# Gathered token fusion, multi-head attention and routed feed-forward over 128 sequences

A Trainium2 kernel in raw Bass, and a series of changes to it. Each change is traced through the code, then its result is given.

The kernel takes 128 sequences of 128 tokens in 32 groups of four: it gathers table rows, fuses and normalizes them, runs four-head attention, then a feed-forward block whose output is weighted by routed coefficients. Each engine runs its own `step(i, odd, half)` through `pipeline`, with the steps at both ends unrolled and, at the default `ahead`, steps 4 to 29 in a two-step `Fori`; in one step the engines work on groups i + 3 down to i - 2. The eight PSUM banks are shared in time: `bank[4]` holds the transposes, half of K and the values in turn, while banks 1 to 3 alternate between Q, K, scores and transposed scores. All order between engines comes from semaphores: `wait` counts per group, and `ends` waits only where the group index is a Python integer, so inside the loop other waits carry that order.

## The inputs

The reference program's inputs, by name, type and shape:

~~~text
x: int32 [128, 128]
L0_tok_emb_table: float32 [25001, 64]
L0_tok_geo_table: float32 [25001, 64]
L0_tok_visit_table: float32 [25001, 24]
L0_tok_w_item: float32 [64, 64]
L0_tok_b_item: float32 [64]
L0_tok_w_geo: float32 [64, 64]
L0_tok_b_geo: float32 [64]
L0_tok_w_visit: float32 [24, 64]
L0_tok_b_visit: float32 [64]
L0_tok_w_fuse: float32 [192, 64]
L0_tok_b_fuse: float32 [64]
L0_tok_ln_gamma: float32 [64]
L0_tok_ln_beta: float32 [64]
L0_attn_Wq: float32 [64, 64]
L0_attn_bq: float32 [64]
L0_attn_Wk: float32 [64, 64]
L0_attn_bk: float32 [64]
L0_attn_Wv: float32 [64, 64]
L0_attn_bv: float32 [64]
L0_attn_Wo: float32 [64, 64]
L0_attn_bo: float32 [64]
L0_ffn_attention_mask: float32 [8, 1, 1, 1024]
L0_ffn_wr: float32 [64, 1]
L0_ffn_br: float32 [1]
L0_ffn_w1: float32 [64, 256]
L0_ffn_b1: float32 [256]
L0_ffn_w2: float32 [256, 64]
L0_ffn_b2: float32 [64]
~~~

## The kernel

This version passes the check below. Parts that the changes do not touch are left out, as marked.

~~~python
from contextlib import ExitStack
import concourse.bass as bass
from concourse import mybir
F32 = mybir.dt.float32
F32R = mybir.dt.float32r
BF16 = mybir.dt.bfloat16
I32 = mybir.dt.int32
ALU = mybir.AluOpType
ACT = mybir.ActivationFunctionType
AX = mybir.AxisListType.X
P = 128
D = 64
VD = 24
FEAT = 2 * D + VD
HEADS = 4
HD = D // HEADS
HID = 4 * D
GB = 4
NG = P // GB
GT = GB * P
KEEP = P // 2 - 1
LN_EPS = 1e-5
SCALE = HD ** -0.5
LOWEST = -3.0e38
FIRST = 4
TAIL = P - GB * 4
PARTS = ((0, TAIL), (TAIL, P))
DVE_SUMS = ((0, 16), (16, 8), (24, 16), (40, 8), (48, 8), (56, 8), (TAIL, 8), (P - GB, GB))
POOL_SUMS = ((64, 8), (72, 8), (80, 8), (88, 8), (96, 8), (104, 8), (TAIL + 8, 4))
ACT_SCALES = (2, 5)
STORES = "DPDDPDDPPPDPDPD"
SPLIT_ROUNDS = 4
_COLS = [
# ... lines 34 to 43 left out
PACKED = _at
def build(nc, ids, table, packed, out):
    with ExitStack() as ctx:
        def sb(name, shape, dt=F32):
            return ctx.enter_context(nc.sbuf_tensor(name, shape, dt))
        def sem(name):
            return ctx.enter_context(nc.semaphore(name))
# ... lines 51 to 63 left out
        R = sb("R", [P, P, D])
        Y = sb("Y", [P, P, D])
        W = sb("W", [P, P])
        idx = [sb(f"idx{p}", [P, GB], I32) for p in range(2)]
        G = [sb(f"G{p}", [P, GB, FEAT]) for p in range(2)]
# ... lines 69 to 90 left out
        V = [sb(f"V{p}", [P, GB, HEADS, HD + 1]) for p in range(2)]
# ... lines 92 to 111 left out
        psum = ctx.enter_context(nc.psum_tensor("psum", [P, 8, 512], F32))
# ... lines 113 to 122 left out
        S = {n: sem(n) for n in (
# ... lines 124 to 142 left out
        passed = sem("passed")
        def wait(eng, name, per, g, k=None, alone=False):
            k = per if k is None else k
            if type(g) is int:
                if g < 0:
                    return
                if g >= NG:
                    g, k = NG - 1, per
            eng.wait_ge(S[name], g * per + k)
            if alone and type(g) is not int:
                eng.sem_inc(passed, 1)
        def ends(eng, name, per, g, k=None, alone=False):
            if type(g) is int:
                wait(eng, name, per, g, k, alone)
        def on(g):
            return type(g) is not int or 0 <= g < NG
        def of(tile, g):
            return tile[:, bass.ds(g * GB, GB)]
        def pipeline(eng, step, ahead=2):
            turns = (NG - ahead - FIRST) // 2
            for i in range(-2, FIRST):
                step(i, i % 2, i // 2)
            with eng.Fori(0, turns) as t:
                for odd in range(2):
                    step(t * 2 + (FIRST + odd), odd, t + FIRST // 2)
            for i in range(FIRST + 2 * turns, NG + 2):
                step(i, i % 2, i // 2)
        def late(i):
            return type(i) is int and i >= NG
        def ffn_bank(d):
            return 1 if late(d + 1) else 6
        Q_BANKS, K_BANKS = (1, 2), (3, 4)
        def two_banks(banks, part=0):
            first, last = banks
            return psum[:, first:last + 1, part * 2 * P:(part + 1) * 2 * P]
        def by_row(tile):
            return tile.rearrange("p (r n) -> p r n", r=2)
        def slot(s):
            at = s % 2 * 2 + s // 2
            return slice(at * P, (at + 1) * P), at
        def wo_bank(e):
            return bank[3] if late(e + 1) else bank[6]
        block = ctx.enter_context(nc.Block())
        @block.sync
        def _(sp):
            sp.dma_start(ids_sb[:, :], ids).then_inc(ids_in, 16)
            sp.dma_start(wt[:, :], packed).then_inc(consts_in, 16)
            sp.wait_ge(zeros_ready, 4)
            sp.wait_ge(bd_zeros_ready, 1)
            def step(i, odd, half):
                b, c = i + 1, i
                if on(c):
                    wait(sp, "max_t_ready", 1, c)
                    wait(sp, "st_ready", GB, c - 1)
                    sp.dma_start(max_row[0:1, :, :].rearrange("p b (h q) -> p (b h) q", h=HEADS
                                                              ).bitcast(F32),
                                 max_t[:, :].bitcast(F32)).then_inc(S["max_row_in"], 16)
                if on(b):
                    wait(sp, "kh_ready", 1, b)
                    wait(sp, "s_ready", GB, b - 1)
                    for h in range(HEADS):
                        rows = slice(32 * h, 32 * h + 32)
                        sp.dma_start(k_bd[rows, :, h, :].bitcast(F32),
                                     k_hi[1 - odd][rows, :].rearrange("p (b k) -> p b k", b=GB
                                                                      ).bitcast(F32)
                                     ).then_inc(S["k_bd_in"], 16)
                    wait(sp, "st_ready", GB, b - 2)
                    for pair in range(2):
                        rows = slice(64 * pair, 64 * pair + 64)
                        sp.dma_start(k_pair[1 - odd][0:64, pair, :].bitcast(F32),
                                     k_hi[1 - odd][rows, :].bitcast(F32)
                                     ).then_inc(k_pair_in[1 - odd], 16)
                    wait(sp, "qs_ready", 1, b)
                    for h in range(HEADS):
                        rows = slice(32 * h, 32 * h + 32)
                        for part in range(2):
                            to = slice(64 * part + 32 * (h % 2), 64 * part + 32 * (h % 2) + 32)
                            sp.dma_start(q_bd[1 - odd][to, :, h // 2, h % 2, :].bitcast(F32),
                                         q_s[rows, :].rearrange("p (b q) -> p b q", b=GB
                                                                ).bitcast(F32)
                                         ).then_inc(q_bd_in[1 - odd], 16)
                    wait(sp, "kl_ready", 1, b)
                    for pair in range(2):
                        rows = slice(64 * pair, 64 * pair + 64)
                        sp.dma_start(k_pair[1 - odd][64:P, pair, :].bitcast(F32),
                                     k_lo[1 - odd][rows, :].bitcast(F32)
                                     ).then_inc(k_pair_in[1 - odd], 16)
            pipeline(sp, step)
            def store(first, count):
                sp.dma_start(out[first:first + count, :, :].rearrange("b t d -> t b d"),
                             R[:, first:first + count, :]).then_inc(stored, 16)
            n_dve = n_pool = 0
            for who in STORES:
# ... lines 236 to 245 left out
        def _(pool):
            def fetch(g, par):
                pool.tensor_copy(idx[par][:, :], of(idx_all, g)).then_inc(S["idx_ready"], 1)
                wait(pool, "idx_ready", 1, g, alone=True)
                wait(pool, "gt_ready", 1, g - 2, alone=True)
                wait(pool, "gv_ready", 1, g - 2, alone=True)
                wait(pool, "u_ready", 1, g - 2, alone=True)
                for b in range(GB):
                    pool.indirect_dma_start(
                        G[par][:, b, :], None, table,
                        bass.IndirectOffsetOnAxis(ap=idx[par][:, b:b + 1], axis=0),
                    ).then_inc(gathered[par], 16)
            def rstd(mv, rs, src, dst, g):
                wait(pool, src, 1, g, alone=True)
                pool.tensor_scalar(rs[:, :], mv[:, :, 1], LN_EPS, None, ALU.add
                                   ).then_inc(S[dst], 1)
                wait(pool, dst, 2, g, 1, alone=True)
                pool.tensor_tensor(rs[:, :], rs[:, :], minus_half[:, :], ALU.pow
                                   ).then_inc(S[dst], 1)
            def visit(g, par, g_half):
                pool.wait_ge(gathered[par], g_half * 64 + 64)
                wait(pool, "vt_ready", 1, g - 1, alone=True)
                pool.tensor_copy(gv[:, :, :], G[par][:, :, 2 * D:FEAT]).then_inc(S["gv_ready"], 1)
            pool.wait_ge(ids_ready, 2)
# ... lines 270 to 281 left out
            def add_routed(n):
                first, count = POOL_SUMS[n]
                part = slice(first, first + count)
                pool.tensor_tensor(Y[:, part, :], Y[:, part, :],
                                   coef[:, part].unsqueeze(2).to_broadcast([P, count, D]),
                                   ALU.mult).then_inc(pool_scaled, 1)
                pool.wait_ge(pool_scaled, n + 1)
                pool.tensor_tensor(R[:, part, :], R[:, part, :], Y[:, part, :], ALU.add
                                   ).then_inc(pool_summed, 1)
            def step(i, odd, half):
                a, d, nxt = i + 2, i - 2, i + 3
                if on(d):
                    rstd(mv3, rs3, "mv3_ready", "rs3_ready", d)
                if on(nxt):
                    fetch(nxt, 1 - odd)
                if on(d):
                    wait(pool, "x3_ready", 1, d, alone=True)
                    wait(pool, "w_ready", 1, d - 1, alone=True)
                    pool.tensor_tensor(xw[:, :, :], x3[:, :, :],
                                       w["wr"].unsqueeze(1).to_broadcast([P, GB, D]), ALU.mult
                                       ).then_inc(S["xw_ready"], 1)
                    pool.tensor_tensor(of(R, d), of(R, d), x3[:, :, :], ALU.add
                                       ).then_inc(S["r_ready"], 1)
                if on(a):
                    wait(pool, "h1_ready", 1, a - 1, alone=True)
                    pool.tensor_tensor(
                        u0[:, :, :], of(valid, a).unsqueeze(2).to_broadcast([P, GB, D]),
                        b_tenth[:, :].unsqueeze(1).to_broadcast([P, GB, D]), ALU.mult
                    ).then_inc(S["u0_ready"], 1)
                    wait(pool, "u0_ready", 1, a, alone=True)
                    pool.tensor_tensor(u[:, :, :], u0[:, :, :], G[odd][:, :, 0:D], ALU.add
                                       ).then_inc(S["u_ready"], 1)
                if on(nxt):
                    visit(nxt, 1 - odd, half + 1 + odd)
                if on(a):
                    rstd(mv1, rs1, "mv1_ready", "rs1_ready", a)
                    wait(pool, "rs1_ready", 2, a, alone=True)
                    pool.tensor_tensor(rs1[:, :], rs1[:, :], of(valid, a), ALU.mult
                                       ).then_inc(S["rm1_ready"], 1)
                if on(a):
                    rstd(mv2, rs2, "mv2_ready", "rs2_ready", a)
                if type(i) is int and i >= NG - 1:
                    pool.wait_ge(coef_ready, 1)
                    wait(pool, "y_ready", 1, TAIL // GB - 1)
                    last = len(POOL_SUMS) - 1
                    for n in (range(2, last) if i > NG else (i - NG + 1,)):
                        add_routed(n)
# ... lines 329 to 333 left out
        def _(act):
            def scale_routed(n):
                act.wait_ge(coef_ready, 1)
                wait(act, "y_ready", 1, TAIL // GB - 1)
                first, count = DVE_SUMS[n]
                for q in range(first, first + count):
                    last = act.activation(Y[:, q, :], Y[:, q, :], ACT.Copy, scale=coef[:, q:q + 1])
                last.then_inc(act_scaled, 1)
            act.wait_ge(consts_ready, 1)
            act.wait_ge(zeros_ready, 3)
            def attention_out(e):
                wait(act, "ot_ready", 1, e)
                ends(act, "wo_ready", 1, e - 1)
                act.activation(o_t[:, :], bank[5][:, 0:GT // 2].bitcast(BF16), ACT.Copy
                               ).then_inc(S["o_t_ready"], 1)
            def step(i, odd, half):
# ... lines 350 to 362 left out
                if on(a):
                    wait(act, "fu_ready", 1, a)
                    ends(act, "ft_ready", 1, a - 1)
                    act.activation(fused[:, :], bank[6][:, 0:2 * P], ACT.Gelu, bias=w["b_fu"]
                                   ).then_inc(S["fused_ready"], 1)
                if on(b):
                    wait(act, "xt_ready", 1, b)
                    ends(act, "v_ready", 1, b - 1)
                    act.activation(x2t[:, :], bank[4][:, 0:2 * P], ACT.Copy).then_inc(S["x2t_ready"], 1)
                if on(c):
                    wait(act, "mt_ready", 1, c)
                    ends(act, "max_row_in", 16, c - 1)
                    act.activation(max_t[:, :], bank[0][0:GB * HEADS, 0:P], ACT.Copy
                                   ).then_inc(S["max_t_ready"], 1)
                if on(b):
                    wait(act, "q_ready", 2, b)
                    ends(act, "qs_ready", 1, b - 1)
                    act.activation(by_row(q_mask[:, :]).bitcast(F32R), two_banks(Q_BANKS),
                                   ACT.Identity, bias=bq_lo[:, :], scale=w["lo_row"]
                                   ).then_inc(S["qm_ready"], 1)
                if late(i):
                    scale_routed(ACT_SCALES[i - NG])
                if on(d):
                    wait(act, "x3t_ready", 1, d)
                    act.activation(x3t[:, :], bank[ffn_bank(d) + 1][:, 0:2 * P], ACT.Copy
                                   ).then_inc(S["x3t_out"], 1)
                if on(e) and late(i):
                    attention_out(e)
                if on(b):
                    wait(act, "k_ready", 2, b)
                    if on(b - 2):
                        act.wait_ge(k_pair_in[1 - odd], (half + odd) * 64)
                    ends(act, "k_bd_in", 64, b - 2)
                    act.activation(by_row(k_hi[1 - odd][:, :]), two_banks(K_BANKS), ACT.Identity,
                                   bias=w["b_k"]).then_inc(S["kh_ready"], 1)
                if on(d):
                    ends(act, "f2_ready", 1, d - 1)
                    for m in range(2):
                        wait(act, "f1_ready", 4, d)
                        act.activation(by_row(hid[:, m, :]), two_banks((ffn_bank(d), ffn_bank(d) + 1), m),
                                       ACT.Gelu_apprx_tanh, bias=w["b_1"][:, m:m + 1]
                                       ).then_inc(S["hid_ready"], 1)
                for s in range(GB):
                    if on(c):
                        ends(act, "pv_ready", 1, c - 1)
                        wait(act, "st_ready", GB, c, s + 1)
                        act.activation(prob[:, s, :, :].rearrange("p h q -> p (h q)"),
                                       bank[s][:, :], ACT.Exp, scale=SCALE
                                       ).then_inc(S["prob_ready"], 1)
                    if s == 0 and on(e) and not late(i):
                        attention_out(e)
            pipeline(act, step)
        @block.vector
        def _(dve):
            dve.wait_ge(ids_in, 16)
# ... lines 418 to 426 left out
            dve.tensor_scalar(b_tenth[:, :], w["beta"], 0.1, None, ALU.mult)
            dve.tensor_tensor(bq_lo[:, :], w["b_q"], w["lo_row"], ALU.mult).then_inc(vector_step, 1)
            dve.wait_ge(vector_step, 1)
            dve.tensor_tensor(wo_rest[:, 0, :], w["w_o"], wo_part[:, 0, :], ALU.subtract
# ... lines 431 to 443 left out
            dve.wait_ge(zeros_ready, 3)
            def stats(src, st, done, g):
                for b in range(GB):
                    last = dve.bn_stats(st[:, b, :], src(b))
                last.then_inc(S[done], 1)
            def moments(st, mv, st_done, mv_done, g):
                wait(dve, st_done, 1, g, alone=True)
                for b in range(GB):
                    last = dve.bn_aggr(mv[:, b, :], st[:, b, :])
                last.then_inc(S[mv_done], 1)
            def normalize(dst, src, mv, rs, done, g):
                for b in range(GB):
                    last = dve.tensor_scalar(dst[:, b, :], src(b), mv[:, b, 0:1], rs[:, b:b + 1],
                                             ALU.subtract, ALU.mult)
                last.then_inc(S[done], 1)
            def kept(g):
                return lambda s: R[:, bass.ds(g * GB + s, 1), :].rearrange("p b d -> p (b d)")
            ft = bank[5][:, 0:GB * D].rearrange("p (b d) -> p b d", b=GB)
            n = [setup_steps]
            def done(ins):
                n[0] += 1
                ins.then_inc(vector_step, 1)
                dve.wait_ge(vector_step, n[0])
            def take_weights(part):
                rows = slice(0, PARTS[part][1] - PARTS[part][0])
                dve.wait_ge(wT_ready, part + 1)
                done(dve.tensor_scalar(wt_rank[rows, :], bank[4 * (1 - part)][rows, 0:P],
                                       w["br"][rows, :], None, ALU.add))
            def rounds(part, r0, r1):
                rows = slice(0, PARTS[part][1] - PARTS[part][0])
                for r in range(r0, r1):
                    src = left if r else wt_rank
                    done(dve.max(top[rows, :], src[rows, :]))
                    done(dve.match_replace(left[rows, :], top[rows, :], src[rows, :], LOWEST))
# ... lines 478 to 493 left out
            def take_coef(part):
                dve.wait_ge(cT_ready, part + 1)
                first, end = PARTS[part]
                dve.tensor_copy(coef[:, first:end], bank[4][:, 0:end - first]
                                ).then_inc(coef_ready, 1)
                dve.wait_ge(coef_ready, part + 1)
            def add_routed(n):
                first, count = DVE_SUMS[n]
                part = slice(first, first + count)
                if n in ACT_SCALES:
                    dve.wait_ge(act_scaled, ACT_SCALES.index(n) + 1)
                else:
                    dve.tensor_tensor(Y[:, part, :], Y[:, part, :],
                                      coef[:, part].unsqueeze(2).to_broadcast([P, count, D]),
                                      ALU.mult).then_inc(scaled, 1)
                    dve.wait_ge(scaled, n + 1 - sum(m < n for m in ACT_SCALES))
                dve.tensor_tensor(R[:, part, :], R[:, part, :], Y[:, part, :], ALU.add
                                  ).then_inc(summed, 1)
            def ffn_out(d):
                wait(dve, "f2_ready", 1, d)
                dve.tensor_tensor(
                    of(Y, d), bank[ffn_bank(d) + 1][:, 0:GB * D].rearrange("p (b d) -> p b d", b=GB),
                    w["b2"].unsqueeze(1).to_broadcast([P, GB, D]), ALU.add
                ).then_inc(S["y_ready"], 1)
            def maxima(c, seqs):
                for s in seqs:
                    wait(dve, "s_ready", GB, c, s + 1)
                    dve.tensor_reduce(neg_max[:, HEADS * s:HEADS * s + HEADS],
                                      bank[s][:, :].rearrange("p (h k) -> p h k", h=HEADS),
                                      AX, ALU.max, negate=True).then_inc(S["max_ready"], 1)
            def step(i, odd, half):
# ... lines 525 to 532 left out
                if on(d):
                    wait(dve, "h2_ready", 1, d, alone=True)
                    stats(kept(d), st3, "st3_ready", d)
                if on(c):
# ... lines 537 to 543 left out
                if on(b):
                    wait(dve, "rs2_ready", 2, b)
                    ends(dve, "xt_ready", 1, b - 1)
                    normalize(x2, kept(b), mv2, rs2, "x2_ready", b)
                if on(c):
# ... lines 549 to 551 left out
                if on(d):
                    wait(dve, "rs3_ready", 2, d)
                    ends(dve, "r_ready", 1, d - 1)
                    ends(dve, "x3t_ready", 1, d - 1)
                    normalize(x3, kept(d), mv3, rs3, "x3_ready", d)
                if on(e):
                    pv = bank[5][:, 0:GB * HEADS * (HD + 1)].rearrange(
                        "p (b h d) -> p b h d", b=GB, h=HEADS)
                    wait(dve, "pv_ready", 1, e)
                    dve.reciprocal(rsum[:, :, :], pv[:, :, :, HD]).then_inc(S["rsum_ready"], 1)
                    wait(dve, "rsum_ready", 1, e)
                    ends(dve, "ot_ready", 1, e - 1)
                    dve.tensor_tensor(
                        o[:, :, 0:D].rearrange("p b (h d) -> p b h d", h=HEADS), pv[:, :, :, 0:HD],
                        rsum[:, :, :].unsqueeze(3).to_broadcast([P, GB, HEADS, HD]), ALU.mult
                    ).then_inc(S["o_ready"], 1)
                if on(b):
                    wait(dve, "qm_ready", 1, b)
                    if on(c):
                        dve.wait_ge(q_bd_in[odd], half * 128 + 128)
                    ends(dve, "s_ready", GB, b - 1)
                    dve.scalar_tensor_tensor(by_row(q_s[:, :]), two_banks(Q_BANKS), w["b_q"],
                                             by_row(q_mask[:, :]), ALU.add, ALU.subtract
                                             ).then_inc(S["qs_ready"], 1)
                if on(a):
                    wait(dve, "ft_ready", 1, a, alone=True)
                    stats(lambda s: ft[:, s, :], st1, "st1_ready", a)
                if on(b):
                    wait(dve, "kh_ready", 1, b)
                    if on(b - 2):
                        dve.wait_ge(k_pair_in[1 - odd], (half + odd) * 64)
                    dve.scalar_tensor_tensor(by_row(k_lo[1 - odd][:, :]), two_banks(K_BANKS), w["b_k"],
                                             by_row(k_hi[1 - odd][:, :]).bitcast(F32),
                                             ALU.add, ALU.subtract).then_inc(S["kl_ready"], 1)
                if on(a):
                    moments(st1, mv1, "st1_ready", "mv1_ready", a)
                    wait(dve, "mv1_ready", 1, a)
                    for s in range(GB):
                        last = dve.scalar_tensor_tensor(t1[:, s, :], ft[:, s, :], mv1[:, s, 0:1],
                                                        g_tenth[:, :], ALU.subtract, ALU.mult)
                    last.then_inc(S["t1_ready"], 1)
                if on(b):
                    wait(dve, "v_ready", 1, b)
                    ends(dve, "pv_ready", 1, b - 2)
                    dve.tensor_tensor(
                        V[1 - odd][:, :, :, 0:HD],
                        bank[4][:, 0:GB * D].rearrange("p (b h d) -> p b h d", b=GB, h=HEADS),
                        w["bv"].rearrange("p (h d) -> p h d", h=HEADS).unsqueeze(1).to_broadcast(
                            [P, GB, HEADS, HD]), ALU.add).then_inc(S["v_out"], 1)
                if on(d):
                    wait(dve, "xw_ready", 1, d)
                    dve.tensor_reduce(of(W, d), xw[:, :, :], AX, ALU.add
                                      ).then_inc(S["w_ready"], 1)
                if on(a):
                    wait(dve, "t1_ready", 1, a, alone=True)
                    ends(dve, "u_ready", 1, a)
                    wait(dve, "rm1_ready", 1, a)
                    for s in range(GB):
                        last = dve.scalar_tensor_tensor(kept(a)(s), t1[:, s, :], rs1[:, s:s + 1],
                                                        u[:, s, :], ALU.mult, ALU.add)
                    last.then_inc(S["h1_ready"], 1)
                if on(a):
                    wait(dve, "h1_ready", 1, a, alone=True)
                    stats(kept(a), st2, "st2_ready", a)
                if type(i) is int and i == NG - 2:
                    rounds(0, 0, SPLIT_ROUNDS)
                if type(i) is int and i == NG - 1:
                    rounds(0, SPLIT_ROUNDS, KEEP // 8)
                    select(0)
                if type(i) is int and i == NG - 1:
# ... lines 622 to 642 left out
        def _(pe):
# ... lines 644 to 646 left out
            def attention_t(e):
                ends(pe, "o_ready", 1, e)
                wait(pe, "t1_ready", 1, e + 3)
                for s in range(GB):
                    last = mm(bank[5][:, s * P // 2:(s + 1) * P // 2].bitcast(BF16),
                              o[:, s, :], ident_bf[:, :], start=True, stop=True,
                              is_transpose=True)
                last.then_inc(S["ot_ready"], 1)
            def project(e):
                wait(pe, "o_t_ready", 1, e)
                if late(e + 1):
                    ends(pe, "prob_ready", GB, e)
                else:
                    ends(pe, "hid_ready", 2, e - 1)
                for s in range(GB):
                    for n in range(3):
                        last = mm(wo_bank(e)[:, s * D:(s + 1) * D],
                                  o_t[0:D + 1, s * P:(s + 1) * P], wo_part[0:D + 1, n, :],
                                  start=(n == 0), stop=(n == 2))
                last.then_inc(S["wo_ready"], 1)
            def ffn_second(d):
                wait(pe, "hid_ready", 2, d)
                for s in range(GB):
                    for m in range(2):
                        last = mm(bank[ffn_bank(d) + 1][:, s * D:(s + 1) * D],
                                  hid[:, m, slot(s)[0]], w["w_2"][:, m * D:(m + 1) * D],
                                  start=(m == 0), stop=(m == 1))
                last.then_inc(S["f2_ready"], 1)
            def weights_t(part):
                first, end = PARTS[part]
                wait(pe, "w_ready", 1, end // GB - 1)
                wait(pe, "v_out", 1, NG - 2 + part)
                mm(bank[4 * (1 - part)][0:end - first, 0:P], W[:, first:end], ident,
                   start=True, stop=True, is_transpose=True).then_inc(wT_ready, 1)
            def coefficients(part):
                rows = slice(0, PARTS[part][1] - PARTS[part][0])
                pe.wait_ge(coefT_ready, part + 1)
                mm(bank[4][:, rows], coef_t[rows, :], ident[rows, rows],
                   start=True, stop=True, is_transpose=True).then_inc(cT_ready, 1)
            def values(e, odd, seqs):
                for s in seqs:
                    for h in range(HEADS):
                        at = (s * HEADS + h) * (HD + 1)
                        last = mm(bank[5][:, at:at + HD + 1], prob[:, s, h, :],
                                  V[1 - odd][:, s, h, :], start=True, stop=True)
                return last
            def scores_t(c, odd, seqs):
                for s in seqs:
                    tok, at = slot(s)
                    mm(bank[s][:, :], ones_r[:, :], max_row[:, s, :], start=True, stop=False)
                    for pair in range(2):
                        last = mm(bank[s][:, pair * 2 * P:(pair + 1) * 2 * P],
                                  k_pair[odd][:, pair, tok],
                                  q_bd[odd][:, at, pair, :, :].rearrange("p h q -> p (h q)"),
                                  start=False, stop=(pair == 1))
                    last.then_inc(S["st_ready"], 1)
            def step(i, odd, half):
                a, b, c, e, d = i + 2, i + 1, i, i - 1, i - 2
                if type(i) is int and i == NG - 2:
                    weights_t(0)
                if type(i) is int and i == NG + 1:
                    weights_t(1)
                if on(a):
                    pe.wait_ge(gathered[odd], (half + 1) * 64 + 64)
                    wait(pe, "v_out", 1, a - 2)
                    for s in range(GB):
                        last = mm(bank[4][:, s * P:(s + 1) * P], G[odd][:, s, 0:2 * D], ident,
                                  start=True, stop=True, is_transpose=True)
                    last.then_inc(S["gt_ready"], 1)
                if on(a):
                    wait(pe, "gv_ready", 1, a)
                    ends(pe, "t1_ready", 1, a - 1)
                    wait(pe, "o_t_ready", 1, a - 4)
                    mm(bank[5][0:GB * VD, 0:P], gv[:, :, :].rearrange("p b d -> p (b d)"), ident,
                       start=True, stop=True, is_transpose=True).then_inc(S["vt_ready"], 1)
                if on(c):
                    wait(pe, "k_bd_in", 64, c)
                    ends(pe, "qs_ready", 1, c)
                    for s in range(GB):
                        wait(pe, "prob_ready", GB, c - 1, s + 1)
                        tok, at = slot(s)
                        mm(bank[s][:, :], q_s[:, tok],
                           k_bd[:, at, :, :].rearrange("p h k -> p (h k)"), start=True, stop=True
                           ).then_inc(S["s_ready"], 1)
                if on(a):
# ... lines 732 to 740 left out
                if on(a):
                    wait(pe, "vt_out", 1, a)
                    ends(pe, "y_ready", 1, a - 5)
                    for n in range(2):
                        last = mm(bank[7][:, n * P:(n + 1) * P],
                                  w["w_vi"][0:GB * VD, n * P:(n + 1) * P], vi_in[0:GB * VD, :],
                                  start=True, stop=True)
# ... lines 748 to 750 left out
                if on(a):
                    wait(pe, "catv_ready", 1, a)
                    mm(bank[6][:, 0:2 * P], w["w_fv"], catv[:, :], start=True, stop=False)
                    for n, wf in enumerate(("w_fe", "w_fo")):
                        last = mm(bank[6][:, 0:2 * P], w[wf],
                                  cat[:, :].rearrange("p (r s q) -> p s r q", r=2, s=2)[:, n],
                                  start=False, stop=(n == 1))
                    last.then_inc(S["fu_ready"], 1)
                if on(b):
                    wait(pe, "x2_ready", 1, b)
                    ends(pe, "gt_out", 1, b + 1)
                    for j in range(2):
                        last = mm(bank[4][:, j * P:(j + 1) * P],
                                  x2[:, 2 * j:2 * j + 2, :].rearrange("p r d -> p (r d)"),
                                  ident, start=True, stop=True, is_transpose=True)
                    last.then_inc(S["xt_ready"], 1)
                if on(e):
                    values(e, odd, (2,))
                if on(c):
                    wait(pe, "max_ready", GB, c)
                    mm(bank[0][:, 0:P], neg_max[:, :], ident, start=True, stop=True,
                       is_transpose=True).then_inc(S["mt_ready"], 1)
                if on(b):
                    wait(pe, "x2t_ready", 1, b)
                    ends(pe, "max_ready", GB, b - 1)
                    for r in range(2):
                        rows = slice(r * D, r * D + D)
                        mm(bank[Q_BANKS[r]][:, 0:2 * P], w["w_q"][rows, :], x2t[rows, :],
                           start=True, stop=True, tile_position=(r * D, 0)
                           ).then_inc(S["q_ready"], 1)
                    for r in range(2):
                        rows = slice(r * D, r * D + D)
                        mm(bank[K_BANKS[r]][:, 0:2 * P], w["w_k"][rows, :], x2t[rows, :],
                           start=True, stop=True, tile_position=(r * D, 0)
                           ).then_inc(S["k_ready"], 1)
                if on(e):
                    values(e, odd, (3,)).then_inc(S["pv_ready"], 1)
                if on(d):
                    wait(pe, "x3_ready", 1, d)
                    ends(pe, "catv_ready", 1, d + 4)
                    for j in range(2):
                        last = mm(bank[ffn_bank(d) + 1][:, j * P:(j + 1) * P],
                                  x3[:, 2 * j:2 * j + 2, :].rearrange("p r d -> p (r d)"),
                                  ident, start=True, stop=True, is_transpose=True)
                    last.then_inc(S["x3t_ready"], 1)
                if on(e) and late(i):
                    attention_t(e)
                    project(e)
                if type(i) is int and i == NG + 1:
                    ffn_second(NG - 2)
                if on(a):
                    wait(pe, "fused_ready", 1, a)
                    wait(pe, "o_ready", 1, a - 3)
                    for n in range(2):
                        last = mm(bank[5][:, n * P:(n + 1) * P], fused[:, n * P:(n + 1) * P],
                                  ident, start=True, stop=True, is_transpose=True)
                    last.then_inc(S["ft_ready"], 1)
                if on(d):
                    wait(pe, "x3t_out", 1, d)
                    ends(pe, "fused_ready", 1, d + 4)
                    for m in range(2):
                        for r in range(2):
                            rows = slice(r * D, r * D + D)
                            mm(bank[ffn_bank(d) + r][:, m * 2 * P:(m + 1) * 2 * P],
                               w["w_1"][rows, m * P:(m + 1) * P], x3t[rows, :],
                               start=True, stop=True, tile_position=(r * D, 0)
                               ).then_inc(S["f1_ready"], 1)
                if on(b):
                    wait(pe, "kl_ready", 1, b)
                    for j in range(2):
                        last = mm(bank[4][:, j * P:(j + 1) * P], x2t[:, j * P:(j + 1) * P],
                                  w["w_v"], start=True, stop=True)
                    last.then_inc(S["v_ready"], 1)
                if on(c):
                    wait(pe, "max_row_in", 16, c)
                    pe.wait_ge(q_bd_in[odd], half * 128 + 128)
                    pe.wait_ge(k_pair_in[odd], half * 64 + 64)
                    wait(pe, "qs_ready", 1, c + 1)
                    scores_t(c, odd, (0, 1))
                if on(c):
                    scores_t(c, odd, (2,))
                    if type(c) is int and c == NG - 1:
                        coefficients(0)
                    wait(pe, "kl_ready", 1, c + 1)
                    scores_t(c, odd, (3,))
                if on(e) and not late(i):
                    attention_t(e)
                if on(d) and not late(i):
                    ffn_second(d)
                if on(e) and not late(i):
                    project(e)
            pipeline(pe, step)
            coefficients(1)
            ffn_second(NG - 1)
def kernel(x, L0_tok_emb_table, L0_tok_geo_table, L0_tok_visit_table, L0_tok_w_item,
           L0_tok_b_item, L0_tok_w_geo, L0_tok_b_geo, L0_tok_w_visit, L0_tok_b_visit,
           L0_tok_w_fuse, L0_tok_b_fuse, L0_tok_ln_gamma, L0_tok_ln_beta, L0_attn_Wq, L0_attn_bq,
           L0_attn_Wk, L0_attn_bk, L0_attn_Wv, L0_attn_bv, L0_attn_Wo, L0_attn_bo,
           L0_ffn_attention_mask, L0_ffn_wr, L0_ffn_br, L0_ffn_w1, L0_ffn_b1, L0_ffn_w2,
# ... lines 850 to 854 left out
    def per_head(wt):
        wt = wt.reshape(wt.shape[0], HEADS, 1, HD)
        return np.broadcast_to(wt, (wt.shape[0], HEADS, 2, HD)).reshape(wt.shape[0], P)
    for n, src in (("w_q", L0_attn_Wq), ("w_k", L0_attn_Wk)):
        c[n][:D] = c[n][D:] = per_head(np.asarray(src).T)
    c["w_v"][:D, :D] = c["w_v"][D:, D:] = np.asarray(L0_attn_Wv).T
# ... lines 861 to 863 left out
    for s in range(GB):
        at = (s // 2) * P + (s % 2) * D
        c["w_vi"][s * VD:(s + 1) * VD, at:at + D] = np.asarray(L0_tok_w_visit)
    wf = np.asarray(L0_tok_w_fuse)
    c["w_fe"][:, :D] = c["w_fo"][:, D:] = wf[:P]
# ... lines 869 to 889 left out
    args = [nc.dram_tensor(n, a.shape, mybir.dt.from_np(a.dtype), kind="ExternalInput").ap()
            for n, a in arrays.items()]
    out = nc.dram_tensor("out", (P, P, D), F32, kind="ExternalOutput").ap()
# ... lines 893 to 896 left out
~~~

## The check

Each version is built for the chip and then run in the instruction-level simulator with its race detector on. The run must end, and the outputs must be finite and agree with the reference within bounds. A version can fail by a data race (a PSUM bank conflict among them), a semaphore race, a deadlock, NaN or inf, wrong values, a read of memory that it has not written, or a refusal by the build. The simulator fills memory that was never written with NaN and refuses most reads of bytes that still belong to an earlier tile.

## Change 1, to the kernel above

~~~diff
--- before.py
+++ after.py
@@ -171,10 +171,10 @@
             return type(i) is int and i >= NG
         def ffn_bank(d):
             return 1 if late(d + 1) else 6
-        Q_BANKS, K_BANKS = (1, 2), (3, 4)
+        Q_BANKS, K_BANKS = (1, 4), (2, 3)
         def two_banks(banks, part=0):
             first, last = banks
-            return psum[:, first:last + 1, part * 2 * P:(part + 1) * 2 * P]
+            return psum[:, first:last + 1:last - first, part * 2 * P:(part + 1) * 2 * P]
         def by_row(tile):
             return tile.rearrange("p (r n) -> p r n", r=2)
         def slot(s):
@@ -816,7 +816,7 @@
                                start=True, stop=True, tile_position=(r * D, 0)
                                ).then_inc(S["f1_ready"], 1)
                 if on(b):
-                    wait(pe, "kl_ready", 1, b)
+                    wait(pe, "qs_ready", 1, b)
                     for j in range(2):
                         last = mm(bank[4][:, j * P:(j + 1) * P], x2t[:, j * P:(j + 1) * P],
                                   w["w_v"], start=True, stop=True)
@@ -828,10 +828,10 @@
                     wait(pe, "qs_ready", 1, c + 1)
                     scores_t(c, odd, (0, 1))
                 if on(c):
+                    wait(pe, "kl_ready", 1, c + 1)
                     scores_t(c, odd, (2,))
                     if type(c) is int and c == NG - 1:
                         coefficients(0)
-                    wait(pe, "kl_ready", 1, c + 1)
                     scores_t(c, odd, (3,))
                 if on(e) and not late(i):
                     attention_t(e)
~~~

The change places Q in banks 1 and 4 and K in banks 2 and 3, and puts the `qs_ready` and `kl_ready` waits before the writes that reuse them. Two things are to be checked: whether every read of Q in `bank[4]` ends before the `w_v` matmuls write it, and whether the `k_lo` read of banks 2 and 3 ends before any score matmul writes them, first and last groups included.

The Q matmul with `r` = 1 writes `bank[4]` after `wait(pe, "x2t_ready", 1, b)`, so the transposes there have been read. `two_banks(Q_BANKS)` slices `1:5:3`, banks 1 and 4. ACT reads them into `q_mask` and raises `qm_ready`; the vector engine waits for it, reads them into `q_s` and raises `qs_ready`. The `w_v` matmuls wait for `qs_ready` at b + 1, which covers both reads.

`two_banks(K_BANKS)` slices `2:4:1`. `k_lo` waits on `kh_ready`, so `kl_ready` of group c + 1 covers `k_hi` and `k_lo`, and the PE takes it before `scores_t(c, odd, (2,))`.

At i = -1 there is no `scores_t`; the next writers are step 0's score matmuls, behind `wait(pe, "v_out", 1, a - 2)` for group 0. `v_out` follows `k_lo` in the vector queue, which the Trainium skill (PSUM — Partial Sum Buffer) calls strict FIFO. At i = 31 no K is written, and the clamped count 32 was already awaited at i = 30.

Verdict: it passes the check.

Result: the version passed the check.

## Change 2, to the kernel above

~~~diff
--- before.py
+++ after.py
@@ -831,7 +831,6 @@
                     scores_t(c, odd, (2,))
                     if type(c) is int and c == NG - 1:
                         coefficients(0)
-                    wait(pe, "kl_ready", 1, c + 1)
                     scores_t(c, odd, (3,))
                 if on(e) and not late(i):
                     attention_t(e)
~~~

The change removes the PE's wait on `kl_ready` for group `c + 1` that stood just before `scores_t(c, odd, (3,))`. Two things are to be checked: whether another wait on the PE orders the `k_lo` read of `bank[3]` before `scores_t` writes that bank, and whether that ordering also holds in the steps at either end of the pipeline, where `on(b)` and `on(c)` differ.

K of group b lies in banks 3 and 4, and `k_lo` raises `kl_ready` to b + 1 once it has read both. In the same step, under `if on(b)`, the PE executes `wait(pe, "kl_ready", 1, b)` before the `w_v` matmuls. Since b = i + 1 and c = i, this is the same count, c + 2, that the removed line asked for. `scores_t(c, odd, (3,))` stands later on the PE, whose matmuls start and complete in program order, so its writes of `bank[3]` follow the read.

At i = -1, b is 0 and c is -1: the PE waits for `kl_ready` at 1 and there is no `scores_t`. The score matmuls of step 0, which write `bank[3]` next, come after that wait.

At i = 31, b is 32 and off, while c is 31 and on. No K is written in this step. The removed line would have been clamped to 32, a count already awaited at i = 30 with b = 31. `bank[3]` holds scores, whose maxima are covered by `wait(pe, "max_ready", GB, c)`.

Verdict: it passes the check.

Result: the version passed the check.

## Change 3, to the kernel above

~~~diff
--- before.py
+++ after.py
@@ -816,6 +816,7 @@
                                start=True, stop=True, tile_position=(r * D, 0)
                                ).then_inc(S["f1_ready"], 1)
                 if on(b):
+                    wait(pe, "qs_ready", 1, b)
                     wait(pe, "kl_ready", 1, b)
                     for j in range(2):
                         last = mm(bank[4][:, j * P:(j + 1) * P], x2t[:, j * P:(j + 1) * P],
@@ -825,10 +826,9 @@
                     wait(pe, "max_row_in", 16, c)
                     pe.wait_ge(q_bd_in[odd], half * 128 + 128)
                     pe.wait_ge(k_pair_in[odd], half * 64 + 64)
-                    wait(pe, "qs_ready", 1, c + 1)
-                    scores_t(c, odd, (0, 1))
+                    scores_t(c, odd, (0,))
                 if on(c):
-                    scores_t(c, odd, (2,))
+                    scores_t(c, odd, (1, 2))
                     if type(c) is int and c == NG - 1:
                         coefficients(0)
                     wait(pe, "kl_ready", 1, c + 1)
~~~

The change moves the PE's `qs_ready` wait from before `scores_t` to before the `w_v` matmuls, and regroups the `scores_t` calls as (0,), (1, 2) and (3,). Two things are to be checked: whether `scores_t` writes banks 1 and 2 only after `q_mask` and `q_s` have read Q there, and whether the vector engine can reach `qs_ready` without anything the PE issues after the moved wait.

Q of group b lies in banks 1 and 2. ACT reads it into `q_mask` and raises `qm_ready`; the vector engine waits on that, computes `q_s` and raises `qs_ready` to b + 1, so this one count covers both reads. The PE takes it before the `w_v` matmuls, and `scores_t` for sequences 0, 1, 2 and 3 is emitted after them in the same step and the same order. With b = c + 1 the count equals the one that stood before `scores_t`. At i = 31, b is off, but no Q is written and count 32 was awaited at i = 30.

Ahead of `q_s` the vector engine waits on `qm_ready`, which needs the earlier `q_ready`, and on `q_bd_in[odd]` for group c, whose transfers SP issued in the preceding step. `k_lo` stands behind `q_s` in the strict FIFO vector queue. The line after the moved wait, `wait(pe, "kl_ready", 1, b)`, already required `k_lo` at this same point, so the moved wait asks for an earlier event and closes no circle.

Verdict: it passes the check.

Result: the version passed the check.

## Change 4, on top of change 1

~~~diff
--- before.py
+++ after.py
@@ -816,7 +816,7 @@
                                start=True, stop=True, tile_position=(r * D, 0)
                                ).then_inc(S["f1_ready"], 1)
                 if on(b):
-                    wait(pe, "qs_ready", 1, b)
+                    wait(pe, "kl_ready", 1, b)
                     for j in range(2):
                         last = mm(bank[4][:, j * P:(j + 1) * P], x2t[:, j * P:(j + 1) * P],
                                   w["w_v"], start=True, stop=True)
@@ -828,10 +828,10 @@
                     wait(pe, "qs_ready", 1, c + 1)
                     scores_t(c, odd, (0, 1))
                 if on(c):
-                    wait(pe, "kl_ready", 1, c + 1)
                     scores_t(c, odd, (2,))
                     if type(c) is int and c == NG - 1:
                         coefficients(0)
+                    wait(pe, "kl_ready", 1, c + 1)
                     scores_t(c, odd, (3,))
                 if on(e) and not late(i):
                     attention_t(e)
~~~

With Q in banks 1 and 4 and K in banks 2 and 3, the change makes the `w_v` matmuls wait on `kl_ready` and puts the later `kl_ready` wait after `scores_t(c, odd, (2,))`. Two things are to be checked: whether `kl_ready` orders the `q_s` read of `bank[4]` before the `w_v` matmuls, and whether the `k_lo` read of `bank[2]` ends before `scores_t` writes it.

Bank 4 holds the second half of Q. ACT reads it for `q_mask`, and the vector engine starts `q_s` only after `wait(dve, "qm_ready", 1, b)`. In that engine's step, `q_s` is issued first, then the `st1` statistics, then `k_lo`, which raises `kl_ready`. Its queue is strict FIFO, so `kl_ready` at b + 1 stands for a finished `q_s`, and through it a finished `q_mask`. The `w_v` matmuls wait for that count before they write `bank[4]`.

Bank 2 holds the first half of K. `k_lo` waits on `kh_ready`, so `kl_ready` at b + 1 covers both reads of K. The PE passes it ahead of `w_v`, and `scores_t(c, odd, (2,))` follows in the same step with c + 1 = b; PE matmuls run in program order.

At i = -1 the `w_v` wait takes `kl_ready` at 1, ahead of step 0's score matmuls. At i = 31, b is off: no K is written, and count 32 was awaited at i = 30.

Verdict: it passes the check.

Result: the version passed the check.

## Change 5, on top of change 1

~~~diff
--- before.py
+++ after.py
@@ -603,7 +603,7 @@
                     dve.tensor_reduce(of(W, d), xw[:, :, :], AX, ALU.add
                                       ).then_inc(S["w_ready"], 1)
                 if on(a):
-                    wait(dve, "t1_ready", 1, a, alone=True)
+                    ends(dve, "t1_ready", 1, a)
                     ends(dve, "u_ready", 1, a)
                     wait(dve, "rm1_ready", 1, a)
                     for s in range(GB):
~~~

The change replaces the vector engine's `wait` on `t1_ready` before the `h1_ready` instructions with `ends`, which waits only when the group index is a Python integer. Two things are to be checked: whether nothing depends on the `passed` increment that the loop no longer makes, and whether the loop's reads of `t1` are ordered after the same engine's writes of it.

`wait` compares `S[name]` and, with `alone=True` in the loop, adds one to `passed`, a semaphore outside `S`. The order of the `t1` accesses comes from the `wait_ge` on `S["t1_ready"]`; the lost increment does not enter into it.

In steps 4 to 29 the index is a loop expression, so `ends(dve, "t1_ready", 1, a)` emits nothing. Four `scalar_tensor_tensor` instructions write `t1[:, s, :]`, and the last raises `t1_ready`. The remaining waits before the reads are `v_ready`, `xw_ready` and `rm1_ready`. The Pool engine reaches `rm1_ready` of group a through `mv1_ready`, raised by `moments` just before the first `t1` write. `v_ready` follows the PE's wait on `qs_ready`, earlier still. None covers the write of `t1[:, 0, :]` that the first `h1` instruction reads.

The race detector demands a semaphore for this read after write. On a chip the `v_out` and `W` instructions stand between, and the Trainium skill (VectorE: DVE Perf Modes) says one intervening instruction removes the stale read, so there the check's rule may be all that is broken.

Verdict: it fails with a data race.

Result: the version failed with a data race.

~~~text
RaceCondition: Single-core race (core 0)
READ(t1) without proper synchronization with prior op WRITE(t1) which is DVE instruction #280, but this READ is only synchronized with DVE instructions through #279.
Prior Instruction I-1857 : DVE TensorScalarPtr wait:S[mv1_ready]>=R[DVE_tmp_1837] out=[dt.float32@t1_set:[[256, 128], [1, 64]]] in=[dt.float32@psum_set+2560:[[4096, 128], [1, 64]], dt.float32@mv1_set:[[8, 128], [1, 1]], dt.float32@g_tenth_set:[[64, 128], [1, 64]]] op0=AluOpType.subtract reverse0=False op1=AluOpType.mult reverse1=False apply_transpose=False is_tensor_scalar_addr=False is_scalar_tensor_tensor=True is_tensor_tensor_scan=False negate_second_output=False 
[cut]
~~~

## Change 6, to the kernel above

~~~diff
--- before.py
+++ after.py
@@ -816,7 +816,7 @@
                                start=True, stop=True, tile_position=(r * D, 0)
                                ).then_inc(S["f1_ready"], 1)
                 if on(b):
-                    wait(pe, "kl_ready", 1, b)
+                    wait(pe, "qs_ready", 1, b)
                     for j in range(2):
                         last = mm(bank[4][:, j * P:(j + 1) * P], x2t[:, j * P:(j + 1) * P],
                                   w["w_v"], start=True, stop=True)
~~~

The change makes the PE wait on `qs_ready` instead of `kl_ready` before the `w_v` matmuls write `bank[4]`. Two things are to be checked: whether the `k_hi` and `k_lo` reads of K in `bank[4]` end before those matmuls write it, and whether the `k_lo` read of `bank[3]` ends before the next score matmul writes that bank.

K of group b lies in columns 0 to 255 of banks 3 and 4, and the two `w_v` matmuls write columns 0 to 255 of `bank[4]`. ACT issues `q_mask` first, raising `qm_ready`, and `k_hi` after it. `q_s` waits for `qm_ready`, and not for `kh_ready`, before it raises `qs_ready`. At i = -1, b = 0, the PE's other wait on ACT after the K matmuls is `fused_ready`, raised ahead of `q_mask`. When `qs_ready` reaches 1, the PE knows that `q_mask` has ended and knows nothing of `k_hi`, the next ACT instruction. The `w_v` matmuls can then write `bank[4]` while `k_hi` reads it, on the same partitions. `k_lo`, which waits on `kh_ready`, is later still and equally exposed.

For `bank[3]`, `wait(pe, "kl_ready", 1, c + 1)` stands before `scores_t(c, odd, (3,))`. After i = -1, the score matmuls of step 0 follow `v_out` of group 0, behind `k_lo` in the strict FIFO vector queue. That bank is ordered; `bank[4]` is not, and a chip can lose K there too.

Verdict: it fails with a data race.

Result: the version failed with a data race.

~~~text
PsumBankConflict: PSUM bank conflict (core 0): PE WRITE(psum) and the earlier Activation READ(psum) both use PSUM bank 4, partitions 0-31, and nothing orders them: the earlier instruction is Activation instruction #13 and engine PE is only synchronized with Activation instructions through #12. Two engines may not access one 2048-byte PSUM bank within the same 32-partition quadrant at the same time, reads included and whether or not their bytes overlap (here partitions 0-127 on Activation and 0-127 on PE): the bank is one single-ported RAM per partition and the hardware does not arbitrate. On trn2 the NEFF runs to completion and NRT reports TRAINIUM_NC_ERROR_TYPE_PSUM_COLLISION (NRT_EXEC_COMPLETED_WITH_ERR, code 1004), a colliding read can return corrupted data and a colliding Activation or DVE write is mostly dropped; measured for every pairing of a PE write, an Activation read or write and a DVE read or write in one block, clean across quadrants and across banks. Order the two with a semaphore wait, or put them on different banks. (neuron-cc's scheduler fences such pairs, in a pass concourse does not run; Tile serializes the accesses to each PSUM bank.)
[cut]
~~~

## Change 7, on top of change 3

~~~diff
--- before.py
+++ after.py
@@ -171,10 +171,8 @@
             return type(i) is int and i >= NG
         def ffn_bank(d):
             return 1 if late(d + 1) else 6
-        Q_BANKS, K_BANKS = (1, 2), (3, 4)
-        def two_banks(banks, part=0):
-            first, last = banks
-            return psum[:, first:last + 1, part * 2 * P:(part + 1) * 2 * P]
+        def two_banks(first, part):
+            return psum[:, first:first + 2, part * 2 * P:(part + 1) * 2 * P]
         def by_row(tile):
             return tile.rearrange("p (r n) -> p r n", r=2)
         def slot(s):
@@ -377,7 +375,7 @@
                 if on(b):
                     wait(act, "q_ready", 2, b)
                     ends(act, "qs_ready", 1, b - 1)
-                    act.activation(by_row(q_mask[:, :]).bitcast(F32R), two_banks(Q_BANKS),
+                    act.activation(by_row(q_mask[:, :]).bitcast(F32R), two_banks(3, 0),
                                    ACT.Identity, bias=bq_lo[:, :], scale=w["lo_row"]
                                    ).then_inc(S["qm_ready"], 1)
                 if late(i):
@@ -393,13 +391,13 @@
                     if on(b - 2):
                         act.wait_ge(k_pair_in[1 - odd], (half + odd) * 64)
                     ends(act, "k_bd_in", 64, b - 2)
-                    act.activation(by_row(k_hi[1 - odd][:, :]), two_banks(K_BANKS), ACT.Identity,
+                    act.activation(by_row(k_hi[1 - odd][:, :]), two_banks(3, 1), ACT.Identity,
                                    bias=w["b_k"]).then_inc(S["kh_ready"], 1)
                 if on(d):
                     ends(act, "f2_ready", 1, d - 1)
                     for m in range(2):
-                        wait(act, "f1_ready", 4, d)
-                        act.activation(by_row(hid[:, m, :]), two_banks((ffn_bank(d), ffn_bank(d) + 1), m),
+                        wait(act, "f1_ready", 4, d, 2 * m + 2)
+                        act.activation(by_row(hid[:, m, :]), two_banks(ffn_bank(d), m),
                                        ACT.Gelu_apprx_tanh, bias=w["b_1"][:, m:m + 1]
                                        ).then_inc(S["hid_ready"], 1)
                 for s in range(GB):
@@ -570,7 +568,7 @@
                     if on(c):
                         dve.wait_ge(q_bd_in[odd], half * 128 + 128)
                     ends(dve, "s_ready", GB, b - 1)
-                    dve.scalar_tensor_tensor(by_row(q_s[:, :]), two_banks(Q_BANKS), w["b_q"],
+                    dve.scalar_tensor_tensor(by_row(q_s[:, :]), two_banks(3, 0), w["b_q"],
                                              by_row(q_mask[:, :]), ALU.add, ALU.subtract
                                              ).then_inc(S["qs_ready"], 1)
                 if on(a):
@@ -580,7 +578,7 @@
                     wait(dve, "kh_ready", 1, b)
                     if on(b - 2):
                         dve.wait_ge(k_pair_in[1 - odd], (half + odd) * 64)
-                    dve.scalar_tensor_tensor(by_row(k_lo[1 - odd][:, :]), two_banks(K_BANKS), w["b_k"],
+                    dve.scalar_tensor_tensor(by_row(k_lo[1 - odd][:, :]), two_banks(3, 1), w["b_k"],
                                              by_row(k_hi[1 - odd][:, :]).bitcast(F32),
                                              ALU.add, ALU.subtract).then_inc(S["kl_ready"], 1)
                 if on(a):
@@ -603,7 +601,7 @@
                     dve.tensor_reduce(of(W, d), xw[:, :, :], AX, ALU.add
                                       ).then_inc(S["w_ready"], 1)
                 if on(a):
-                    wait(dve, "t1_ready", 1, a, alone=True)
+                    ends(dve, "t1_ready", 1, a)
                     ends(dve, "u_ready", 1, a)
                     wait(dve, "rm1_ready", 1, a)
                     for s in range(GB):
@@ -773,16 +771,12 @@
                 if on(b):
                     wait(pe, "x2t_ready", 1, b)
                     ends(pe, "max_ready", GB, b - 1)
-                    for r in range(2):
-                        rows = slice(r * D, r * D + D)
-                        mm(bank[Q_BANKS[r]][:, 0:2 * P], w["w_q"][rows, :], x2t[rows, :],
-                           start=True, stop=True, tile_position=(r * D, 0)
-                           ).then_inc(S["q_ready"], 1)
-                    for r in range(2):
-                        rows = slice(r * D, r * D + D)
-                        mm(bank[K_BANKS[r]][:, 0:2 * P], w["w_k"][rows, :], x2t[rows, :],
-                           start=True, stop=True, tile_position=(r * D, 0)
-                           ).then_inc(S["k_ready"], 1)
+                    for part, (name, done) in enumerate((("w_q", "q_ready"), ("w_k", "k_ready"))):
+                        for r in range(2):
+                            rows = slice(r * D, r * D + D)
+                            mm(bank[3 + r][:, part * 2 * P:(part + 1) * 2 * P], w[name][rows, :],
+                               x2t[rows, :], start=True, stop=True, tile_position=(r * D, 0)
+                               ).then_inc(S[done], 1)
                 if on(e):
                     values(e, odd, (3,)).then_inc(S["pv_ready"], 1)
                 if on(d):
~~~

The change puts Q and K in separate halves of banks 3 and 4, lets each `hid` half wait for only its own `f1_ready` increments, and turns the `t1_ready` wait into `ends`. Two things are to be checked: whether matmuls writing one half of a bank are safe beside reads of its other half, and whether the loop's `t1` reads are ordered after the same engine's writes.

Both parts now go to `bank[3 + r]`: Q in columns 0 to 255, K in columns 256 to 511. The PE issues two Q matmuls, raising `q_ready` by 2, then the K matmul for `r` = 0 into `bank[3]` with no wait between. ACT starts `q_mask` at `q_ready` 2 and reads banks 3 and 4 on all 128 partitions. Nothing orders that read against the K matmul. The Trainium skill (PSUM — Partial Sum Buffer) forbids two engines in one bank and quadrant at once even at disjoint columns, so this can collide on a chip too. It is met at i = -1, with b = 0.

The `hid` reads have the same fault: `m` = 0 waits for two `f1_ready` increments while the PE writes the other half of the same banks. Their first group is d = 0, at i = 2.

For `t1`, `ends` emits nothing in the loop, and `rm1_ready` reaches back only to `mv1_ready`, raised before the `t1` writes. Those reads are unordered too, from i = 4, after the bank conflict.

Verdict: it fails with a data race.

Result: the version failed with a data race.

~~~text
PsumBankConflict: PSUM bank conflict (core 0): Activation READ(psum) and the earlier PE WRITE(psum) both use PSUM bank 3, partitions 0-31, and nothing orders them: the earlier instruction is PE instruction #29 and engine Activation is only synchronized with PE instructions through #28. Two engines may not access one 2048-byte PSUM bank within the same 32-partition quadrant at the same time, reads included and whether or not their bytes overlap (here partitions 0-127 on PE and 0-127 on Activation): the bank is one single-ported RAM per partition and the hardware does not arbitrate. On trn2 the NEFF runs to completion and NRT reports TRAINIUM_NC_ERROR_TYPE_PSUM_COLLISION (NRT_EXEC_COMPLETED_WITH_ERR, code 1004), a colliding read can return corrupted data and a colliding Activation or DVE write is mostly dropped; measured for every pairing of a PE write, an Activation read or write and a DVE read or write in one block, clean across quadrants and across banks. Order the two with a semaphore wait, or put them on different banks. (neuron-cc's scheduler fences such pairs, in a pass concourse does not run; Tile serializes the accesses to each PSUM bank.)
[cut]
~~~

## Change 8, to the kernel above

~~~diff
--- before.py
+++ after.py
@@ -697,7 +697,7 @@
                     for pair in range(2):
                         last = mm(bank[s][:, pair * 2 * P:(pair + 1) * 2 * P],
                                   k_pair[odd][:, pair, tok],
-                                  q_bd[odd][:, at, pair, :, :].rearrange("p h q -> p (h q)"),
+                                  q_bd[odd][:, s, pair, :, :].rearrange("p h q -> p (h q)"),
                                   start=False, stop=(pair == 1))
                     last.then_inc(S["st_ready"], 1)
             def step(i, odd, half):
~~~

The change makes `scores_t` index the sequence dimension of `q_bd` with `s` instead of the `at` that `slot(s)` returns. Two things are to be checked: whether the queries at `q_bd[odd][:, s]` belong to the same sequence as the keys at `k_pair[odd][:, pair, tok]`, and whether they belong to the same sequence as the maxima in `max_row[:, s, :]`.

`slot(s)` returns `at` = 0, 2, 1, 3 for `s` = 0, 1, 2, 3. The `x2` transposes put sequence 2j + r at rows `r * D` onward and column block j of `x2t`. The Q matmul for `r` fills block pair r of `q_s`, so sequence s sits in block `s % 2 * 2 + s // 2`. The SP transfers copy `q_s` into `q_bd` with its block as dimension 1, and `k_hi` and `k_lo` reach `k_pair` in the same column order. `tok` selects block `at`, the keys of sequence s. `q_bd[odd][:, 1]` holds the queries of sequence 2, and `q_bd[odd][:, 2]` those of sequence 1.

`maxima` reads `bank[s]`, scored from `q_s[:, tok]` and `k_bd[:, at, :, :]`, so `max_row[:, s, :]` belongs to sequence s. For `s` = 1 and 2 the maxima and keys therefore meet the other sequence's queries.

Sequences 0 and 3 of each group are unchanged. In the other two, 64 of the 128 sequences, `prob` weights the values by the wrong queries, and the attention output is wrong.

Verdict: it gives wrong values.

Result: the version gave wrong values.

~~~text
output 0 (128, 128, 64): relative error 3.887e-01 (under 2e-2 is asked for); farthest at (42, 37, 0): -1.0373419523239136 for 13.514144897460938
~~~
